# Normalised 3x3 convolution with binarised activations and weights, plus residual add

A Trainium2 kernel in raw Bass, and a series of changes to it. Each change is traced through the code, then its result is given.

The kernel handles 32 images as 16 pairs. Sync loads each pair, the tensor engine transposes it into `x_ps`, the scalar engine copies it to `x_ch` and takes three signs against `neg_thr`, and vector and Pool weigh and sum those signs into a high and a low FP16 part. Setup signs the filter five ways, solves a small least-squares system for the filter weights on the vector engine and turns the result into `w_mm` and `w_edge`. The tensor engine then accumulates each half of a pair in `conv_ps`, transposes the scaled result back, and the vector engine adds the constant and the input before the store. Each engine runs its own queue, with pairs staggered across a step loop from -2 on every queue but Pool's, and counting semaphores order every buffer between queues.

## The inputs

The reference program's inputs, by name, type and shape:

~~~text
x: float32 [32, 56, 56, 32]
L0_conv_W: float32 [3, 3, 32, 32]
L0_conv_beta: float32 [3]
L0_conv_v: float32 [3]
L0_conv_bias: float32 [3]
~~~

## The kernel

This version passes the check below.

~~~python
from contextlib import ExitStack
import concourse.bass as bass
from concourse import mybir
FP32 = mybir.dt.float32
FP16 = mybir.dt.float16
ALU = mybir.AluOpType
ACT = mybir.ActivationFunctionType
AX = mybir.AxisListType
IMAGES, H, W, C = 32, 56, 56, 32
TAPS = 3
N_ACT = 3
M_FIL = 5
PAIRS = IMAGES // 2
ROWS = 2 * H
G = 4
BLOCKS = W // G
POS = BLOCKS * ROWS
HP = H + 2
BANK = 512
HALF_BLOCKS = [range(0, 8), range(8, 14)]
PER_BANK = [4, 3]
LEAD = 4
X_SLOTS, CH_SLOTS, S_SLOTS = 6, 3, 3
WARM = 4
GRID = 2.0 ** 9
LO_SCALE = 2.0 ** 10
W_SCALE = 2.0 ** 10
ROUND = 1.5 * 2.0 ** 23
GN_EPS = 1e-5
GC = C // 2
GP = GC * (M_FIL + 1)
def preact_conv_kernel(nc, x, w, beta, v, bias, out):
    ctx = ExitStack()
    with ctx:
        def sb(name, shape, dt=FP32):
            return ctx.enter_context(nc.sbuf_tensor(name, shape, dt))
        def ps(name, shape):
            return ctx.enter_context(nc.psum_tensor(name, shape, FP32))
        def sem(name):
            return ctx.enter_context(nc.semaphore(name))
        x_nat = [sb(f"x_nat{i}", [ROWS, (W + 1) * C]) for i in range(X_SLOTS)]
        y_nat = [sb(f"y_nat{i}", [ROWS, W * C]) for i in range(2)]
        x_ch = [sb(f"x_ch{i}", [128, BLOCKS, 2, H]) for i in range(CH_SLOTS)]
        signs = [sb(f"signs{i}", [128, N_ACT, BLOCKS, 2, H], FP16) for i in range(2)]
        hi_part = [sb(f"hi_part{n}", [128, POS], FP16) for n in (1, 2)]
        lo_part = [sb(f"lo_part{n}", [128, POS], FP16) for n in (1, 2)]
        half_hi = sb("half_hi", [128, POS], FP16)
        s_even = [sb(f"s_even{i}", [128, 2, 2 * BLOCKS, HP], FP16) for i in range(S_SLOTS)]
        s_odd = [sb(f"s_odd{i}", [128, 2, 2 * BLOCKS, HP], FP16) for i in range(S_SLOTS)]
        y_ch = [sb(f"y_ch{f}", [128, len(HALF_BLOCKS[f]) * ROWS]) for f in range(2)]
        raw_stats = [sb(f"raw_stats{i}", [128, 2, 2, 6]) for i in range(2)]
        lane_stats = [sb(f"lane_stats{i}", [128, 2, 3]) for i in range(2)]
        spread_stats = [sb(f"spread_stats{i}", [128, G, 6]) for i in range(2)]
        moments = [sb(f"moments{i}", [128, 2, 2]) for i in range(2)]
        root = sb("root", [128, 2])
        inv_root = sb("inv_root", [128, 2])
        twice_dev = sb("twice_dev", [128, 3, 2])
        scaled_dev = sb("scaled_dev", [128, N_ACT, 2])
        neg_thr = [sb(f"neg_thr{i}", [128, N_ACT, 2]) for i in range(2)]
        ident = sb("ident", [128, 128])
        own_group = sb("own_group", [128, G])
        same_ch = sb("same_ch", [128, G, C])
        same_ch_row = sb("same_ch_row", [128, C])
        ones = sb("ones", [128, 128])
        eps_col = sb("eps_col", [128, 1])
        params_row = sb("params_row", [1, 3, N_ACT])
        params = sb("params", [128, 3, N_ACT])
        beta_bias = sb("beta_bias", [128, N_ACT])
        magn = sb("magn", [128, N_ACT])
        pick = sb("pick", [128, 2, N_ACT])
        order = sb("order", [128, 2, N_ACT])
        tmp = sb("tmp", [128, 9, N_ACT])
        ratio_hi = sb("ratio_hi", [128, 2])
        ratio_lo = sb("ratio_lo", [128, 2])
        w_raw = sb("w_raw", [128, TAPS, 2, C])
        filt = sb("filt", [128, TAPS, 2, C, M_FIL + 1])
        gram_prod = sb("gram_prod", [GP, M_FIL + 1, GC])
        w_stat = sb("w_stat", [128, 16])
        w_bias = sb("w_bias", [128, M_FIL])
        gram_lane = sb("gram_lane", [GP, M_FIL + 1])
        gram_spread = sb("gram_spread", [GP, M_FIL, M_FIL + 1])
        own_filter = sb("own_filter", [GP, M_FIL])
        same_col = sb("same_col", [GP, GC])
        gram = sb("gram", [128, M_FIL, M_FIL + 1])
        outer = sb("outer", [128, M_FIL, M_FIL + 1])
        neg_row = sb("neg_row", [128, M_FIL, M_FIL + 1])
        inv = sb("inv", [128, M_FIL])
        size = sb("size", [128, 3])
        w_parts = sb("w_parts", [128, TAPS * 2 * C, M_FIL])
        w_eff = sb("w_eff", [128, TAPS, 2, C])
        w_mm = sb("w_mm", [128, 3, TAPS, 2, C], FP16)
        w_edge = sb("w_edge", [128, 3, TAPS, 2, C], FP16)
        y_scale = sb("y_scale", [128, 1])
        y_const = sb("y_const", [128, 1])
        x_ps = ps("x_ps", [128, 2, BANK])
        y_ps = ps("y_ps", [128, 2, BANK])
        conv_ps = [ps(f"conv_ps{f}", [128, 2, BANK]) for f in range(2)]
        stat_ps = x_ps[:, 0, 464:464 + 6 * G]
        w_sum_ps = conv_ps[0][:, 0, 0:2]
        params_ps = conv_ps[1][:, 0, 0:3 * N_ACT]
        gram_ps = conv_ps[0][0:GP, 0, 0:GP]
        solve_ps = conv_ps[0][:, 1, 0:M_FIL * (M_FIL + 1)]
        x_left = [sem(f"x_left{i}") for i in range(X_SLOTS)]
        x_right = [sem(f"x_right{i}") for i in range(X_SLOTS)]
        x_transposed = sem("x_transposed")
        x_copied = sem("x_copied")
        lanes_ready = sem("lanes_ready")
        gathered = sem("gathered")
        moments_ready = sem("moments_ready")
        root_ready = sem("root_ready")
        inv_ready = sem("inv_ready")
        thr_ready = sem("thr_ready")
        signed = sem("signed")
        half_made = sem("half_made")
        lo_weighed = sem("lo_weighed")
        hi_made, lo_made = sem("hi_made"), sem("lo_made")
        hi_shifted = [sem(f"hi_shifted{i}") for i in range(S_SLOTS)]
        lo_shifted = [sem(f"lo_shifted{i}") for i in range(S_SLOTS)]
        conv_done = sem("conv_done")
        y_scaled = sem("y_scaled")
        y_transposed = sem("y_transposed")
        y_added = sem("y_added")
        y_stored = [sem(f"y_stored{i}") for i in range(2)]
        ident_zero, ident_ready = sem("ident_zero"), sem("ident_ready")
        same_ch_ready = sem("same_ch_ready")
        pads_ready = sem("pads_ready")
        order_ready = sem("order_ready")
        ratios_ready = sem("ratios_ready")
        divisor_ready, inverse_ready = sem("divisor_ready"), sem("inverse_ready")
        pool_vec = sem("pool_vec")
        params_loaded = sem("params_loaded")
        params_spread = sem("params_spread")
        params_ready = sem("params_ready")
        w_loaded = sem("w_loaded")
        consts_ready = sem("consts_ready")
        w_lane_stats = sem("w_lane_stats")
        w_summed = sem("w_summed")
        w_var_ready = sem("w_var_ready")
        w_root_ready = sem("w_root_ready")
        w_bias_ready = sem("w_bias_ready")
        w_signed = sem("w_signed")
        w_copied = sem("w_copied")
        corners_zero = sem("corners_zero")
        gram_made = sem("gram_made")
        gram_lanes = sem("gram_lanes")
        gram_summed = sem("gram_summed")
        w_ready = sem("w_ready")
        edge_zero, edge_ready = sem("edge_zero"), sem("edge_ready")
        y_scale_ready = sem("y_scale_ready")
        vec = sem("vec")
        x_pairs = x.rearrange("(n a) h w c -> n (a h) (w c)", a=2)
        out_pairs = out.rearrange("(n a) h w c -> n (a h) (w c)", a=2)
        IN_COLS = [slice(0, 32 * C), slice(32 * C, W * C)]
        OUT_COLS = [slice(0, 32 * C), slice(32 * C, W * C)]
        def real(q):
            return 0 <= q < PAIRS
        def half_bank(f):
            return PER_BANK[f] * ROWS
        def load_filter(eng, o):
            eng.dma_start(w_raw[C * o:C * (o + TAPS), :, o, :], w.rearrange("a k i o -> (k i) a o"))\
                .then_inc(w_loaded, 16)
        block = ctx.enter_context(nc.Block())
        @block.sync
        def _(sp):
            def load_x(q, f):
                s = q % X_SLOTS
                loaded = (x_left, x_right)[f][s]
                sp.dma_start(x_nat[s][:, IN_COLS[f]], x_pairs[q][:, IN_COLS[f]]).then_inc(loaded, 16)
                if f == 1:
                    sp.dma_start(x_nat[s][:, W * C:], x_pairs[q][:, 0:C]).then_inc(loaded, 16)
            def store(q, f):
                b = q % 2
                sp.wait_ge(y_added, 2 * q + f + 1)
                if f == 0:
                    sp.dma_start(out_pairs[q][:, C:33 * C], y_nat[b][:, 0:32 * C]).then_inc(y_stored[b], 16)
                else:
                    sp.dma_start(out_pairs[q][:, 33 * C:], y_nat[b][:, 32 * C:55 * C]).then_inc(y_stored[b], 16)
                    sp.dma_start(out_pairs[q][:, 0:C], y_nat[b][:, 55 * C:]).then_inc(y_stored[b], 16)
            def shift(q, part):
                b = q % S_SLOTS
                sp.wait_ge((hi_made, lo_made)[part], q + 1)
                done = (hi_shifted, lo_shifted)[part][b]
                sp.dma_start(s_odd[b][0:64, part], s_even[b][64:128, part]).then_inc(done, 16)
                sp.dma_start(s_odd[b][64:128, part, 0:26], s_even[b][0:64, part, 2:28]).then_inc(done, 16)
                sp.dma_start(s_odd[b][64:128, part, 26:28], s_even[b][0:64, part, 0:2]).then_inc(done, 16)
            load_filter(sp, 0)
            load_x(0, 0)
            load_x(0, 1)
            for q in range(1, X_SLOTS):
                load_x(q, 0)
                load_x(q, 1)
            for p in range(-2, PAIRS):
                if real(p):
                    store(p, 0)
                if real(p + 2):
                    shift(p + 2, 0)
                    shift(p + 2, 1)
                if real(p):
                    store(p, 1)
                    if real(p + X_SLOTS):
                        load_x(p + X_SLOTS, 0)
                        load_x(p + X_SLOTS, 1)
            for b in range(2):
                sp.wait_ge(y_stored[b], 48 * (PAIRS // 2))
        @block.gpsimd
        def _(pool):
            pool.memset(ident[:], 0.0).then_inc(ident_zero, 1)
            pool.wait_ge(ident_zero, 1)
            pool.affine_select(out=ident[:], in_=ident[:], compare_op=ALU.not_equal, fill=1.0, base=0,
                               pattern=[[-1, 128]], channel_multiplier=1).then_inc(ident_ready, 1)
            tt, ts = nc.gpsimd.tensor_tensor, nc.gpsimd.tensor_scalar
            done = {"n": 0}
            def mark(ins):
                ins.then_inc(pool_vec, 1)
                done["n"] += 1
            def link(ins):
                mark(ins)
                pool.wait_ge(pool_vec, done["n"])
            def order_beta():
                pool.wait_ge(params_ready, 1)
                mark(nc.gpsimd.tensor_copy(tmp[:, 1, :], params[:, 0, :]))
                mark(ts(tmp[:, 2, :], params[:, 1, :], 0.5, 0.5, ALU.subtract, ALU.mult))
                for n in range(N_ACT):
                    link(ts(magn[:, n:n + 1], params[:, 0, n:n + 1], -1.0, params[:, 0, n:n + 1], ALU.mult, ALU.max))
                mark(ts(tmp[:, 0, 1:2], magn[:, 1:2], magn[:, 2:3], 1.0, ALU.is_ge, ALU.mult))
                mark(ts(tmp[:, 0, 0:1], magn[:, 0:1], magn[:, 1:2], 1.0, ALU.is_ge, ALU.mult))
                link(ts(tmp[:, 0, 2:3], magn[:, 0:1], magn[:, 2:3], 1.0, ALU.is_ge, ALU.mult))
                link(tt(pick[:, 0, 0:1], tmp[:, 0, 0:1], tmp[:, 0, 2:3], ALU.mult))
                link(ts(pick[:, 1, 0:1], pick[:, 0, 0:1], -1.0, 1.0, ALU.mult, ALU.add))
                link(tt(pick[:, 0, 1:2], tmp[:, 0, 1:2], pick[:, 1, 0:1], ALU.mult))
                link(tt(pick[:, 0, 2:3], pick[:, 1, 0:1], pick[:, 0, 1:2], ALU.subtract))
                link(ts(pick[:, 1, 1:3], pick[:, 0, 1:3], -1.0, 1.0, ALU.mult, ALU.add))
                src = tmp[:, 1:3, :]
                mark(tt(tmp[:, 3:5, :], src, pick[:, 0:1, :].broadcast_to([128, 2, N_ACT]), ALU.mult))
                mark(tt(tmp[:, 5:7, 0:2], src[:, :, 1:3], pick[:, 1:2, 1:3].broadcast_to([128, 2, 2]), ALU.mult))
                link(tt(tmp[:, 7:9, 0:2], src[:, :, 0:1].broadcast_to([128, 2, 2]),
                        pick[:, 0:1, 1:3].broadcast_to([128, 2, 2]), ALU.mult))
                tt(order[:, :, 1:3], tmp[:, 5:7, 0:2], tmp[:, 7:9, 0:2], ALU.add).then_inc(order_ready, 1)
                tt(order[:, :, 0:1], tmp[:, 3:5, 0:1], tmp[:, 3:5, 1:2], ALU.add).then_inc(order_ready, 1)
                pool.wait_ge(order_ready, 2)
                tt(order[:, :, 0:1], order[:, :, 0:1], tmp[:, 3:5, 2:3], ALU.add).then_inc(order_ready, 1)
                pool.wait_ge(order_ready, 3)
            def split_ratios():
                link(ts(tmp[:, 5, 0:1], order[:, 0, 0:1], 0.0, 1.0, ALU.is_equal, ALU.mult))
                tt(tmp[:, 5, 1:2], tmp[:, 5, 0:1], order[:, 0, 0:1], ALU.add).then_inc(divisor_ready, 1)
                pool.wait_ge(inverse_ready, 1)
                link(ts(tmp[:, 6, 0:2], order[:, 0, 1:3], tmp[:, 5, 2:3], 1.0, ALU.mult, ALU.mult))
                link(ts(tmp[:, 7, 0:2], tmp[:, 6, 0:2], GRID, ROUND, ALU.mult, ALU.add))
                ts(ratio_hi[:], tmp[:, 7, 0:2], ROUND, 1.0 / GRID, ALU.subtract, ALU.mult).then_inc(ratios_ready, 1)
                pool.wait_ge(ratios_ready, 1)
                tt(ratio_lo[:], tmp[:, 6, 0:2], ratio_hi[:], ALU.subtract).then_inc(ratios_ready, 1)
                pool.wait_ge(ratios_ready, 2)
                ts(ratio_lo[:], ratio_lo[:], LO_SCALE, 1.0, ALU.mult, ALU.mult).then_inc(ratios_ready, 1)
            for b in range(S_SLOTS):
                edge = s_even[b][:].rearrange("p s r h -> p (s r) h")
                pool.memset(edge[:, :, 0], 0.0).then_inc(pads_ready, 1)
                pool.memset(edge[:, :, HP - 1], 0.0).then_inc(pads_ready, 1)
            pool.wait_ge(pads_ready, 2 * S_SLOTS)
            pool.memset(w_edge[:], 0.0).then_inc(edge_zero, 1)
            pool.wait_ge(edge_zero, 1)
            pool.wait_ge(w_loaded, 32)
            pool.tensor_copy(filt[0:96, :, 0, :, M_FIL], w_raw[0:96, :, 0, :]).then_inc(w_copied, 1)
            def thresholds(q):
                mom = moments[q % 2]
                pool.wait_ge(moments_ready, 2 * (q + 1))
                link(ts(twice_dev[:, 0, :], mom[:, :, 1], GN_EPS, 1.0, ALU.add, ALU.mult))
                pool.wait_ge(inv_ready, q + 1)
                link(tt(twice_dev[:, 1, :], twice_dev[:, 0, :], inv_root[:], ALU.mult))
                link(tt(twice_dev[:, 2, :], twice_dev[:, 1, :], root[:], ALU.add))
                link(tt(scaled_dev[:], twice_dev[:, 2:3, :].broadcast_to([128, N_ACT, 2]),
                        order[:, 1, :].unsqueeze(2).broadcast_to([128, N_ACT, 2]), ALU.mult))
                tt(neg_thr[q % 2][:], scaled_dev[:], mom[:, :, 0].unsqueeze(1).broadcast_to([128, N_ACT, 2]),
                   ALU.subtract).then_inc(thr_ready, 1)
            def weigh_low_first(q):
                pool.wait_ge(signed, 6 * q + 2)
                if q:
                    pool.wait_ge(lo_made, q)
                ts(lo_part[0][:], signs[q % 2][:, 1].rearrange("p i a h -> p (i a h)"), ratio_lo[:, 0:1], 1.0,
                   ALU.mult, ALU.mult).then_inc(lo_weighed, 1)
            def weigh_low_second(q):
                pool.wait_ge(signed, 6 * q + 4)
                pool.wait_ge(half_made, q + 1)
                ts(lo_part[1][:], signs[q % 2][:, 2].rearrange("p i a h -> p (i a h)"), ratio_lo[:, 1:2], 1.0,
                   ALU.mult, ALU.mult).then_inc(lo_weighed, 1)
            pool.wait_ge(w_copied, 1)
            pool.wait_ge(w_signed, M_FIL)
            pool.memset(filt[0:C, :, 1, :, 0:M_FIL], 0.0).then_inc(corners_zero, 1)
            pool.memset(filt[3 * C:4 * C, :, 0, :, 0:M_FIL], 0.0).then_inc(corners_zero, 1)
            pool.wait_ge(corners_zero, 2)
            order_beta()
            thresholds(0)
            split_ratios()
            pool.wait_ge(ratios_ready, 3)
            pool.wait_ge(thr_ready, 1)
            weigh_low_first(0)
            weigh_low_second(0)
            thresholds(1)
            pool.wait_ge(thr_ready, 2)
            pool.wait_ge(w_ready, 3)
            for o in range(2):
                at = slice(64 * o, 64 * (o + 1))
                pool.tensor_copy(w_edge[at, :, :, o, :], w_mm[at, :, :, o, :]).then_inc(edge_ready, 1)
            pool.wait_ge(edge_ready, 2)
            for q in range(1, PAIRS):
                weigh_low_first(q)
                weigh_low_second(q)
                if real(q + 1):
                    thresholds(q + 1)
        @block.scalar
        def _(act):
            load_filter(act, 1)
            for i, t in enumerate((beta, v, bias)):
                act.dma_start(params_row[:, i, :], t.unsqueeze(0)).then_inc(params_loaded, 16)
            def copy_in(q, f):
                k = 2 * q + f
                n = half_bank(f)
                at = HALF_BLOCKS[f].start * ROWS
                to = x_ch[q % CH_SLOTS][:].rearrange("p i a h -> p (i a h)")[:, at:at + 2 * n]
                if f == 0 and real(q - CH_SLOTS):
                    act.wait_ge(signed, 6 * (q - CH_SLOTS + 1))
                act.wait_ge(x_transposed, k + 1)
                act.activation(to.rearrange("p (b n) -> p b n", b=2), x_ps[:, :, 0:n],
                               ACT.Copy).then_inc(x_copied, 1)
            def sign(q, n):
                for a in range(2):
                    act.activation(signs[q % 2][:, n, :, a, :], x_ch[q % CH_SLOTS][:, :, a, :], ACT.Sign,
                                   bias=neg_thr[q % 2][:, n, a:a + 1]).then_inc(signed, 1)
            def take_root(q):
                act.wait_ge(moments_ready, 2 * (q + 1))
                act.activation(root[:], moments[q % 2][:, :, 1], ACT.Sqrt, bias=eps_col[:]).then_inc(root_ready, 1)
            def scale_out(p, f):
                k = 2 * p + f
                n = half_bank(f)
                act.wait_ge(conv_done, k + 1)
                if real(p - 1):
                    act.wait_ge(y_transposed, k - 1)
                act.activation(y_ch[f][:].rearrange("p (b n) -> p b n", b=2), conv_ps[f][:, :, 0:n], ACT.Copy,
                               scale=y_scale[:]).then_inc(y_scaled, 1)
            def begin_signs(q):
                act.wait_ge(thr_ready, q + 1)
                if real(q - 2):
                    act.wait_ge(hi_made, q - 1)
                    act.wait_ge(lo_weighed, 2 * (q - 1))
                sign(q, 1)
            def sign_filter(m):
                act.wait_ge(w_bias_ready, m + 1)
                act.activation(filt[:, :, :, :, m], w_raw[:], ACT.Sign, bias=w_bias[:, m:m + 1]).then_inc(w_signed, 1)
            def step(p):
                if real(p + 2):
                    sign(p + 2, 2)
                if real(p):
                    scale_out(p, 1)
                if real(p + 2):
                    sign(p + 2, 0)
                if real(p + 3):
                    take_root(p + 3)
                if real(p + LEAD):
                    copy_in(p + LEAD, 0)
                if p == -1:
                    begin_signs(2)
                    act.wait_ge(y_scale_ready, 1)
                if real(p + 1):
                    scale_out(p + 1, 0)
                if real(p + LEAD):
                    copy_in(p + LEAD, 1)
                if real(p + 3) and p != -1:
                    begin_signs(p + 3)
            act.wait_ge(w_var_ready, 1)
            act.activation(w_stat[:, 5:6], w_stat[:, 4:5], ACT.Sqrt).then_inc(w_root_ready, 1)
            for m in range(3):
                sign_filter(m)
            copy_in(0, 0)
            for m in range(3, M_FIL):
                sign_filter(m)
            copy_in(0, 1)
            act.wait_ge(consts_ready, 1)
            take_root(0)
            copy_in(1, 0)
            begin_signs(0)
            copy_in(1, 1)
            for p in range(-2, PAIRS):
                step(p)
        @block.vector
        def _(dve):
            done = {"n": 0}
            def mark(ins):
                ins.then_inc(vec, 1)
                done["n"] += 1
                return done["n"]
            def settle(n=None):
                dve.wait_ge(vec, done["n"] if n is None else n)
            def link(ins):
                mark(ins)
                settle()
            tt, ts, stt = nc.vector.tensor_tensor, nc.vector.tensor_scalar, nc.vector.scalar_tensor_tensor
            nc.vector.memset(w_raw[0:C, :, 1, :], 0.0)
            nc.vector.memset(w_raw[3 * C:4 * C, :, 0, :], 0.0)
            for i in range(2):
                mark(nc.vector.memset(lane_stats[i][:], 1.0))
            nc.vector.memset(ones[:], 1.0)
            nc.vector.memset(eps_col[:], GN_EPS).then_inc(consts_ready, 1)
            def masks():
                dve.wait_ge(ident_ready, 1)
                mark(nc.vector.reduce_sum(own_group[:], ident[:].rearrange("p (g c) -> p g c", g=G), axis=AX.X))
                n = mark(nc.vector.reduce_sum(same_ch_row[:], ident[:].rearrange("p (g c) -> p c g", g=G), axis=AX.X))
                col = ident[0:GP, 0:GP].rearrange("p (c m) -> p m c", c=GC)
                mark(nc.vector.reduce_sum(own_filter[:], col[:, 0:M_FIL], axis=AX.X))
                mark(nc.vector.reduce_sum(same_col[:], col.rearrange("p m c -> p c m"), axis=AX.X))
                settle(n)
                nc.vector.tensor_copy(same_ch[:], same_ch_row[:].unsqueeze(1).broadcast_to([128, G, C]))\
                    .then_inc(same_ch_ready, 1)
            def filter_lanes():
                dve.wait_ge(w_loaded, 32)
                link(nc.vector.bn_stats(w_stat[0:96, 6:12], w_raw[0:96, :, 0, :]))
                link(nc.vector.bn_aggr(w_stat[0:96, 0:2], w_stat[0:96, 6:12]))
                link(tt(w_stat[0:96, 2:3], w_stat[0:96, 0:1], w_stat[0:96, 0:1], ALU.mult))
                tt(w_stat[0:96, 1:2], w_stat[0:96, 1:2], w_stat[0:96, 2:3], ALU.add).then_inc(w_lane_stats, 1)
            def filter_var():
                dve.wait_ge(w_summed, 1)
                link(ts(w_stat[:, 12:14], w_sum_ps, 1.0 / 96, None, ALU.mult))
                link(tt(w_stat[:, 3:4], w_stat[:, 12:13], w_stat[:, 12:13], ALU.mult))
                tt(w_stat[:, 4:5], w_stat[:, 13:14], w_stat[:, 3:4], ALU.subtract).then_inc(w_var_ready, 1)
            def filter_bias():
                dve.wait_ge(w_root_ready, 1)
                dve.wait_ge(w_var_ready, 1)
                link(nc.vector.reciprocal(w_stat[:, 14:15], w_stat[:, 5:6]))
                link(tt(w_stat[:, 14:15], w_stat[:, 14:15], w_stat[:, 4:5], ALU.mult))
                link(tt(w_stat[:, 15:16], w_stat[:, 14:15], w_stat[:, 5:6], ALU.add))
                for m in range(M_FIL):
                    u = -1.0 + m * 2.0 / (M_FIL - 1)
                    stt(w_bias[:, m:m + 1], w_stat[:, 15:16], 0.5 * u, w_stat[:, 12:13],
                        ALU.mult, ALU.subtract).then_inc(w_bias_ready, 1)
            def filter_gram():
                dve.wait_ge(gram_made, 1)
                link(tt(gram_prod[:], gram_ps.rearrange("p (c m) -> p m c", c=GC),
                        same_col[:].unsqueeze(1).broadcast_to([GP, M_FIL + 1, GC]), ALU.mult))
                link(nc.vector.reduce_sum(gram_lane[:], gram_prod[:], axis=AX.X))
                tt(gram_spread[:], own_filter[:].unsqueeze(2).broadcast_to([GP, M_FIL, M_FIL + 1]),
                   gram_lane[:].unsqueeze(1).broadcast_to([GP, M_FIL, M_FIL + 1]), ALU.mult).then_inc(gram_lanes, 1)
            def eliminate(m):
                r = M_FIL - 1 - m
                mark(nc.vector.reciprocal(inv[:, m:m + 1], gram[:, m, m:m + 1]))
                if r:
                    mark(tt(outer[:, m + 1:, m + 1:],
                            gram[:, m, m + 1:M_FIL].unsqueeze(2).broadcast_to([128, r, r + 1]),
                            gram[:, m, m + 1:].unsqueeze(1).broadcast_to([128, r, r + 1]), ALU.mult))
                settle()
                if r:
                    mark(stt(gram[:, m + 1:, m + 1:], outer[:, m + 1:, m + 1:], inv[:, m:m + 1],
                             gram[:, m + 1:, m + 1:], ALU.mult, ALU.subtract))
                n = done["n"]
                mark(ts(neg_row[:, m, m + 1:], gram[:, m, m + 1:], inv[:, m:m + 1], -1.0, ALU.mult, ALU.mult))
                settle(n)
            neg_alpha = neg_row[:, :, M_FIL]
            def substitute():
                settle()
                for m in range(M_FIL - 1, 0, -1):
                    link(stt(neg_alpha[:, 0:m], neg_row[:, 0:m, m], neg_alpha[:, m:m + 1], neg_alpha[:, 0:m],
                             ALU.mult, ALU.add))
            def filter_parts():
                neg_w = w_eff[:].rearrange("p a o c -> p (a o c)")
                fl = filt[:].rearrange("p a o c m -> p (a o c) m")[:, :, 0:M_FIL]
                dve.wait_ge(corners_zero, 2)
                mark(stt(w_stat[:, 6:11], neg_alpha, -1.0, neg_alpha, ALU.mult, ALU.max))
                link(tt(w_parts[:], fl, neg_alpha.unsqueeze(1).broadcast_to([128, TAPS * 2 * C, M_FIL]), ALU.mult))
                mark(nc.vector.reduce_sum(size[:, 0:1], w_stat[:, 6:11], axis=AX.X))
                link(nc.vector.reduce_sum(neg_w, w_parts[:], axis=AX.X))
                link(nc.vector.reciprocal(size[:, 1:2], size[:, 0:1]))
                link(ts(size[:, 2:3], size[:, 1:2], -W_SCALE, None, ALU.mult))
                dve.wait_ge(order_ready, 3)
                ts(y_scale[:], size[:, 0:1], order[:, 0, 0:1], 1.0 / W_SCALE, ALU.mult, ALU.mult)\
                    .then_inc(y_scale_ready, 1)
                wm = [w_mm[:, i].rearrange("p a o c -> p (a o c)") for i in range(3)]
                ts(wm[0], neg_w, size[:, 2:3], None, ALU.mult).then_inc(w_ready, 1)
                dve.wait_ge(w_ready, 1)
                stt(wm[1], neg_w, size[:, 2:3], wm[0], ALU.mult, ALU.subtract).then_inc(w_ready, 1)
                ts(wm[2], wm[0], 1.0 / LO_SCALE, None, ALU.mult).then_inc(w_ready, 1)
                mark(tt(beta_bias[:], params[:, 0, :], params[:, 2, :], ALU.mult))
                link(nc.vector.reduce_sum(w_stat[:, 0:1], neg_alpha, axis=AX.X))
                link(nc.vector.reduce_sum(w_stat[:, 1:2], beta_bias[:], axis=AX.X))
                mark(stt(y_const[:], w_stat[:, 0:1], -1.0, w_stat[:, 1:2], ALU.mult, ALU.mult))
            def flat(q, n):
                return signs[q % 2][:, n].rearrange("p i a h -> p (i a h)")
            def rows(t):
                return t[:].rearrange("p (r h) -> p r h", h=H)
            def inner(q, part):
                return s_even[q % S_SLOTS][:, part, :, 1:1 + H]
            def add_x(p, f):
                k = 2 * p + f
                n = PER_BANK[f] * 128
                at = OUT_COLS[f].start
                b = p % 2
                dve.wait_ge(y_transposed, k + 1)
                if f == 0 and real(p - 2):
                    dve.wait_ge(y_stored[b], 48 * (p // 2))
                stt(y_nat[b][:, at:at + 2 * n].rearrange("p (b n) -> p b n", b=2), y_ps[0:ROWS, :, 0:n],
                    y_const[0:ROWS, :],
                    x_nat[p % X_SLOTS][:, C + at:C + at + 2 * n].rearrange("p (b n) -> p b n", b=2),
                    ALU.add, ALU.add).then_inc(y_added, 1)
            def lane_moments(q, f):
                dve.wait_ge(x_copied, 2 * q + f + 1)
                i = HALF_BLOCKS[f]
                for a in range(2):
                    mark(nc.vector.bn_stats(raw_stats[q % 2][:, a, f, :],
                                            x_ch[q % CH_SLOTS][:, i.start:i.stop, a, :]))
            def spread_lanes(q):
                b = q % 2
                settle()
                for a in range(2):
                    mark(nc.vector.bn_aggr(lane_stats[b][:, a, 1:3],
                                           raw_stats[b][:, a].rearrange("p i s -> p (i s)")))
                settle()
                tt(spread_stats[b][:], own_group[:].unsqueeze(2).broadcast_to([128, G, 6]),
                   lane_stats[b][:].rearrange("p a s -> p (a s)").unsqueeze(1).broadcast_to([128, G, 6]),
                   ALU.mult).then_inc(lanes_ready, 1)
            def pair_moments(q):
                dve.wait_ge(gathered, q + 1)
                st = stat_ps.rearrange("p (g a s) -> p g a s", g=G, a=2)
                for a in range(2):
                    nc.vector.bn_aggr(moments[q % 2][:, a, :], st[:, :, a, :]).then_inc(moments_ready, 1)
            def invert_root(q):
                dve.wait_ge(root_ready, q + 1)
                if q:
                    dve.wait_ge(thr_ready, q)
                nc.vector.reciprocal(inv_root[:], root[:]).then_inc(inv_ready, 1)
            def weigh_high(q):
                dve.wait_ge(signed, 6 * q + 2)
                mark(ts(hi_part[0][:], flat(q, 1), ratio_hi[:, 0:1], None, ALU.mult))
                dve.wait_ge(signed, 6 * q + 4)
                mark(ts(hi_part[1][:], flat(q, 2), ratio_hi[:, 1:2], None, ALU.mult))
            def sum_half(q):
                settle()
                tt(half_hi[:], hi_part[0][:], hi_part[1][:], ALU.add).then_inc(half_made, 1)
            def sum_high(q):
                dve.wait_ge(half_made, q + 1)
                dve.wait_ge(signed, 6 * q + 6)
                if real(q - S_SLOTS):
                    dve.wait_ge(conv_done, 2 * (q - S_SLOTS) + 2)
                tt(inner(q, 0), rows(half_hi), signs[q % 2][:, 0].rearrange("p i a h -> p (i a) h"), ALU.add)\
                    .then_inc(hi_made, 1)
            def sum_low(q):
                dve.wait_ge(lo_weighed, 2 * (q + 1))
                tt(inner(q, 1), rows(lo_part[0]), rows(lo_part[1]), ALU.add).then_inc(lo_made, 1)
            def step(p):
                q, r, t = p + 2, p + 3, p + LEAD
                if real(q):
                    weigh_high(q)
                    sum_half(q)
                if real(p):
                    add_x(p, 0)
                if real(r):
                    pair_moments(r)
                if real(q):
                    sum_high(q)
                if real(r):
                    invert_root(r)
                if real(p):
                    add_x(p, 1)
                if real(q):
                    sum_low(q)
                if p == -2:
                    filter_parts()
                if real(t):
                    lane_moments(t, 0)
                    lane_moments(t, 1)
                    spread_lanes(t)
            filter_lanes()
            masks()
            filter_var()
            filter_bias()
            dve.wait_ge(params_spread, 1)
            nc.vector.tensor_copy(params[:].rearrange("p i n -> p (i n)"), params_ps).then_inc(params_ready, 1)
            lane_moments(0, 0)
            lane_moments(0, 1)
            spread_lanes(0)
            filter_gram()
            pair_moments(0)
            invert_root(0)
            dve.wait_ge(gram_summed, 1)
            link(nc.vector.tensor_copy(gram[:], solve_ps.rearrange("p (m n) -> p m n", m=M_FIL)))
            eliminate(0)
            eliminate(1)
            dve.wait_ge(divisor_ready, 1)
            nc.vector.reciprocal(tmp[:, 5, 2:3], tmp[:, 5, 1:2]).then_inc(inverse_ready, 1)
            lane_moments(1, 0)
            eliminate(2)
            lane_moments(1, 1)
            spread_lanes(1)
            eliminate(3)
            eliminate(4)
            substitute()
            dve.wait_ge(ratios_ready, 3)
            dve.wait_ge(pads_ready, 2 * S_SLOTS)
            for p in range(-2, PAIRS):
                step(p)
        @block.tensor
        def _(pe):
            def bring_in(q, f):
                k = 2 * q + f
                s = q % X_SLOTS
                if f == 0:
                    pe.wait_ge(x_left[s], 16 * (q // X_SLOTS + 1))
                else:
                    pe.wait_ge(x_right[s], 32 * (q // X_SLOTS + 1))
                if k:
                    pe.wait_ge(x_copied, k)
                for j, i in enumerate(HALF_BLOCKS[f]):
                    at = (j % PER_BANK[f]) * ROWS
                    last = nc.tensor.transpose(x_ps[:, j // PER_BANK[f], at:at + ROWS],
                                               x_nat[s][:, 128 * i:128 * (i + 1)], ident[0:ROWS, 0:ROWS])
                last.then_inc(x_transposed, 1)
            def gather_lanes(q):
                pe.wait_ge(lanes_ready, q + 1)
                if q:
                    pe.wait_ge(moments_ready, 2 * q)
                nc.tensor.matmul(stat_ps, same_ch[:].rearrange("p g c -> p (g c)"),
                                 spread_stats[q % 2][:].rearrange("p g s -> p (g s)"),
                                 start=True, stop=True).then_inc(gathered, 1)
            PRODUCTS = [(0, 0), (0, 1), (1, 2)]
            def convolve(p, f):
                b = p % S_SLOTS
                if f == 0:
                    pe.wait_ge(hi_made, p + 1)
                    pe.wait_ge(hi_shifted[b], 48 * (p // S_SLOTS + 1))
                if real(p - 1):
                    pe.wait_ge(y_scaled, 2 * (p - 1) + f + 1)
                if p == 0 and f == 1:
                    pe.wait_ge(edge_ready, 2)
                for j in range(2):
                    n = PER_BANK[f]
                    r0 = 2 * (HALF_BLOCKS[f].start + j * n)
                    at_edge = f == 1 and j == 1
                    m = n - 1 if at_edge else n
                    low, high = conv_ps[f][0:64, j], conv_ps[f][64:128, j]
                    for i, (part, kind) in enumerate(PRODUCTS):
                        if f == 0 and j == 0 and part == 1:
                            pe.wait_ge(lo_made, p + 1)
                            pe.wait_ge(lo_shifted[b], 48 * (p // S_SLOTS + 1))
                        if p == 0 and f == 0 and j == 0:
                            pe.wait_ge(w_ready, i + 1)
                        for t in range(TAPS):
                            first, end = i == 0 and t == 0, i == 2 and t == TAPS - 1
                            wt = w_mm[:, kind, t].rearrange("p o c -> p (o c)")
                            last = nc.tensor.matmul(low[:, 0:n * ROWS], wt,
                                                    s_even[b][:, part, r0:r0 + 2 * n, t:t + H],
                                                    start=first, stop=end)
                            last = nc.tensor.matmul(high[:, 0:m * ROWS], wt,
                                                    s_odd[b][:, part, r0:r0 + 2 * m, t:t + H],
                                                    start=first, stop=end and not at_edge)
                            if at_edge:
                                we = w_edge[:, kind, t].rearrange("p o c -> p (o c)")
                                last = nc.tensor.matmul(high[:, m * ROWS:n * ROWS], we,
                                                        s_odd[b][:, part, r0 + 2 * m:r0 + 2 * n, t:t + H],
                                                        start=False, stop=end)
                last.then_inc(conv_done, 1)
            def bring_out(p, f):
                k = 2 * p + f
                pe.wait_ge(y_scaled, k + 1)
                if k:
                    pe.wait_ge(y_added, k)
                for j in range(len(HALF_BLOCKS[f])):
                    at = (j % PER_BANK[f]) * 128
                    last = nc.tensor.transpose(y_ps[0:ROWS, j // PER_BANK[f], at:at + 128],
                                               y_ch[f][:, j * ROWS:(j + 1) * ROWS], ident[:])
                last.then_inc(y_transposed, 1)
            def step(p):
                if real(p):
                    convolve(p, 1)
                    bring_out(p, 0)
                if p == -1:
                    pe.wait_ge(hi_made, 1)
                    for _ in range(WARM):
                        nc.tensor.matmul(y_ps[:, 1, 0:128], ones[:], ones[:], start=True, stop=True)
                if real(p + LEAD):
                    bring_in(p + LEAD, 0)
                if real(p + 3) and p != -1:
                    gather_lanes(p + 3)
                if real(p + 1):
                    convolve(p + 1, 0)
                if p == -1:
                    gather_lanes(2)
                if real(p):
                    bring_out(p, 1)
                if real(p + LEAD):
                    bring_in(p + LEAD, 1)
            pe.wait_ge(w_lane_stats, 1)
            pe.wait_ge(consts_ready, 1)
            nc.tensor.matmul(w_sum_ps, ones[0:96, :], w_stat[0:96, 0:2], start=True, stop=True)\
                .then_inc(w_summed, 1)
            pe.wait_ge(params_loaded, 48)
            nc.tensor.matmul(params_ps, ones[0:1, :], params_row[:].rearrange("p i n -> p (i n)"),
                             start=True, stop=True).then_inc(params_spread, 1)
            pe.wait_ge(ident_ready, 1)
            bring_in(0, 0)
            bring_in(0, 1)
            pe.wait_ge(w_signed, M_FIL)
            pe.wait_ge(w_copied, 1)
            pe.wait_ge(w_var_ready, 1)
            for a in range(TAPS):
                for h in range(C // GC):
                    col = slice(GC * h, GC * (h + 1))
                    fc = filt[0:96, a, 0, col, :].rearrange("p c m -> p (c m)")
                    last = nc.tensor.matmul(gram_ps, fc, fc, start=a + h == 0,
                                            stop=(a + 1) * (h + 1) == TAPS * (C // GC))
            last.then_inc(gram_made, 1)
            pe.wait_ge(same_ch_ready, 1)
            gather_lanes(0)
            pe.wait_ge(gram_lanes, 1)
            nc.tensor.matmul(solve_ps, ones[0:GP, :], gram_spread[:].rearrange("p m n -> p (m n)"),
                             start=True, stop=True).then_inc(gram_summed, 1)
            pe.wait_ge(moments_ready, 2)
            bring_in(1, 0)
            bring_in(1, 1)
            for p in range(-2, PAIRS):
                step(p)
_INS = ["x", "L0_conv_W", "L0_conv_beta", "L0_conv_v", "L0_conv_bias"]
def kernel(**inputs):
    import numpy as np
    import concourse.bacc as bacc
    from concourse.bass_utils import run_bass_kernel_spmd
    nc = bacc.Bacc("TRN2", target_bir_lowering=False, num_devices=1)
    arrays, args = {}, []
    for name in _INS:
        a = np.ascontiguousarray(inputs[name])
        arrays[f"in_{name}"] = a
        args.append(nc.dram_tensor(f"in_{name}", a.shape, mybir.dt.from_np(a.dtype), kind="ExternalInput").ap())
    out = nc.dram_tensor("out_0", inputs["x"].shape, FP32, kind="ExternalOutput").ap()
    preact_conv_kernel(nc, *args, out)
    r = run_bass_kernel_spmd(nc, [arrays], core_ids=[0])
    return r.results[0]["out_0"]
~~~

## The check

Each version is built for the chip and then run in the instruction-level simulator with its race detector on. The run must end, and the outputs must be finite and agree with the reference within bounds. A version can fail by a data race (a PSUM bank conflict among them), a semaphore race, a deadlock, NaN or inf, wrong values, a read of memory that it has not written, or a refusal by the build. The simulator fills memory that was never written with NaN and refuses most reads of bytes that still belong to an earlier tile.

## Change 1, to the kernel above

~~~diff
--- before.py
+++ after.py
@@ -63,7 +63,6 @@
         same_ch_row = sb("same_ch_row", [128, C])
         ones = sb("ones", [128, 128])
         eps_col = sb("eps_col", [128, 1])
-        params_row = sb("params_row", [1, 3, N_ACT])
         params = sb("params", [128, 3, N_ACT])
         beta_bias = sb("beta_bias", [128, N_ACT])
         magn = sb("magn", [128, N_ACT])
@@ -97,7 +96,6 @@
         conv_ps = [ps(f"conv_ps{f}", [128, 2, BANK]) for f in range(2)]
         stat_ps = x_ps[:, 0, 464:464 + 6 * G]
         w_sum_ps = conv_ps[0][:, 0, 0:2]
-        params_ps = conv_ps[1][:, 0, 0:3 * N_ACT]
         gram_ps = conv_ps[0][0:GP, 0, 0:GP]
         solve_ps = conv_ps[0][:, 1, 0:M_FIL * (M_FIL + 1)]
         x_left = [sem(f"x_left{i}") for i in range(X_SLOTS)]
@@ -129,8 +127,7 @@
         divisor_ready, inverse_ready = sem("divisor_ready"), sem("inverse_ready")
         pool_vec = sem("pool_vec")
         params_loaded = sem("params_loaded")
-        params_spread = sem("params_spread")
-        params_ready = sem("params_ready")
+        bias_loaded = sem("bias_loaded")
         w_loaded = sem("w_loaded")
         consts_ready = sem("consts_ready")
         w_lane_stats = sem("w_lane_stats")
@@ -217,7 +214,7 @@
                 mark(ins)
                 pool.wait_ge(pool_vec, done["n"])
             def order_beta():
-                pool.wait_ge(params_ready, 1)
+                pool.wait_ge(params_loaded, 32)
                 mark(nc.gpsimd.tensor_copy(tmp[:, 1, :], params[:, 0, :]))
                 mark(ts(tmp[:, 2, :], params[:, 1, :], 0.5, 0.5, ALU.subtract, ALU.mult))
                 for n in range(N_ACT):
@@ -260,6 +257,9 @@
             pool.wait_ge(edge_zero, 1)
             pool.wait_ge(w_loaded, 32)
             pool.tensor_copy(filt[0:96, :, 0, :, M_FIL], w_raw[0:96, :, 0, :]).then_inc(w_copied, 1)
+            order_beta()
+            split_ratios()
+            pool.wait_ge(ratios_ready, 3)
             def thresholds(q):
                 mom = moments[q % 2]
                 pool.wait_ge(moments_ready, 2 * (q + 1))
@@ -287,11 +287,7 @@
             pool.memset(filt[0:C, :, 1, :, 0:M_FIL], 0.0).then_inc(corners_zero, 1)
             pool.memset(filt[3 * C:4 * C, :, 0, :, 0:M_FIL], 0.0).then_inc(corners_zero, 1)
             pool.wait_ge(corners_zero, 2)
-            order_beta()
             thresholds(0)
-            split_ratios()
-            pool.wait_ge(ratios_ready, 3)
-            pool.wait_ge(thr_ready, 1)
             weigh_low_first(0)
             weigh_low_second(0)
             thresholds(1)
@@ -309,8 +305,9 @@
         @block.scalar
         def _(act):
             load_filter(act, 1)
-            for i, t in enumerate((beta, v, bias)):
-                act.dma_start(params_row[:, i, :], t.unsqueeze(0)).then_inc(params_loaded, 16)
+            act.dma_start(params[:, 1, :], v.partition_broadcast(128)).then_inc(params_loaded, 16)
+            act.dma_start(params[:, 0, :], beta.partition_broadcast(128)).then_inc(params_loaded, 16)
+            act.dma_start(params[:, 2, :], bias.partition_broadcast(128)).then_inc(bias_loaded, 16)
             def copy_in(q, f):
                 k = 2 * q + f
                 n = half_bank(f)
@@ -376,8 +373,8 @@
             act.wait_ge(consts_ready, 1)
             take_root(0)
             copy_in(1, 0)
+            copy_in(1, 1)
             begin_signs(0)
-            copy_in(1, 1)
             for p in range(-2, PAIRS):
                 step(p)
         @block.vector
@@ -475,6 +472,8 @@
                 dve.wait_ge(w_ready, 1)
                 stt(wm[1], neg_w, size[:, 2:3], wm[0], ALU.mult, ALU.subtract).then_inc(w_ready, 1)
                 ts(wm[2], wm[0], 1.0 / LO_SCALE, None, ALU.mult).then_inc(w_ready, 1)
+                dve.wait_ge(bias_loaded, 16)
+                dve.wait_ge(params_loaded, 32)
                 mark(tt(beta_bias[:], params[:, 0, :], params[:, 2, :], ALU.mult))
                 link(nc.vector.reduce_sum(w_stat[:, 0:1], neg_alpha, axis=AX.X))
                 link(nc.vector.reduce_sum(w_stat[:, 1:2], beta_bias[:], axis=AX.X))
@@ -568,20 +567,18 @@
             masks()
             filter_var()
             filter_bias()
-            dve.wait_ge(params_spread, 1)
-            nc.vector.tensor_copy(params[:].rearrange("p i n -> p (i n)"), params_ps).then_inc(params_ready, 1)
             lane_moments(0, 0)
             lane_moments(0, 1)
             spread_lanes(0)
             filter_gram()
             pair_moments(0)
+            dve.wait_ge(divisor_ready, 1)
+            nc.vector.reciprocal(tmp[:, 5, 2:3], tmp[:, 5, 1:2]).then_inc(inverse_ready, 1)
             invert_root(0)
             dve.wait_ge(gram_summed, 1)
             link(nc.vector.tensor_copy(gram[:], solve_ps.rearrange("p (m n) -> p m n", m=M_FIL)))
             eliminate(0)
             eliminate(1)
-            dve.wait_ge(divisor_ready, 1)
-            nc.vector.reciprocal(tmp[:, 5, 2:3], tmp[:, 5, 1:2]).then_inc(inverse_ready, 1)
             lane_moments(1, 0)
             eliminate(2)
             lane_moments(1, 1)
@@ -687,9 +684,6 @@
             pe.wait_ge(consts_ready, 1)
             nc.tensor.matmul(w_sum_ps, ones[0:96, :], w_stat[0:96, 0:2], start=True, stop=True)\
                 .then_inc(w_summed, 1)
-            pe.wait_ge(params_loaded, 48)
-            nc.tensor.matmul(params_ps, ones[0:1, :], params_row[:].rearrange("p i n -> p (i n)"),
-                             start=True, stop=True).then_inc(params_spread, 1)
             pe.wait_ge(ident_ready, 1)
             bring_in(0, 0)
             bring_in(0, 1)
~~~

The change loads `params` by three partition-broadcast DMAs instead of through a matmul, computes `order_beta` and `split_ratios` earlier, drops a `thr_ready` wait, and moves a reciprocal and `copy_in(1, 1)` forward. Two things are to be checked: whether `params_loaded` and `bias_loaded` cover every read of `params`, and whether the `divisor_ready` and `inverse_ready` waits can both be met in the new order.

`order_beta` reads rows 0 and 1 of `params` behind `pool.wait_ge(params_loaded, 32)`. Two DMAs feed that semaphore, 16 each, so 32 needs both in full; the Trainium skill's page "DMA: Bandwidth & Descriptors" says that only the full increment means the data has landed. Row 2 has its own `bias_loaded`. The `beta_bias` product reads rows 0 and 2 after `bias_loaded` 16 and `params_loaded` 32. Every read is covered.

Pool runs `order_beta()` and `split_ratios()` right after the copy that raises `w_copied`, so `divisor_ready` needs only finished loads and Pool's own counts. The vector queue reaches its `divisor_ready` wait after `pair_moments(0)`, for which Pool owes only `ident_ready` and `w_copied`, both raised earlier. Its reciprocal raises `inverse_ready`, and `split_ratios` ends before `thresholds(0)` asks for `inv_ready`.

Without the `thr_ready` wait, `weigh_low_first(0)` still waits for `signed` 2, which follows `thr_ready` 1. `copy_in(1, 1)` needs `x_transposed` 4, whose transposes wait for `x_copied` 3 from `copy_in(1, 0)`.

Verdict: it passes the check.

Result: the version passed the check.

## Change 2, to the kernel above

~~~diff
--- before.py
+++ after.py
@@ -376,8 +376,8 @@
             act.wait_ge(consts_ready, 1)
             take_root(0)
             copy_in(1, 0)
+            copy_in(1, 1)
             begin_signs(0)
-            copy_in(1, 1)
             for p in range(-2, PAIRS):
                 step(p)
         @block.vector
@@ -459,17 +459,20 @@
                              ALU.mult, ALU.add))
             def filter_parts():
                 neg_w = w_eff[:].rearrange("p a o c -> p (a o c)")
-                fl = filt[:].rearrange("p a o c m -> p (a o c) m")[:, :, 0:M_FIL]
+                fl = [filt[:, :, :, :, m].rearrange("p a o c -> p (a o c)") for m in range(M_FIL)]
                 dve.wait_ge(corners_zero, 2)
                 mark(stt(w_stat[:, 6:11], neg_alpha, -1.0, neg_alpha, ALU.mult, ALU.max))
-                link(tt(w_parts[:], fl, neg_alpha.unsqueeze(1).broadcast_to([128, TAPS * 2 * C, M_FIL]), ALU.mult))
+                link(ts(neg_w, fl[0], neg_alpha[:, 0:1], None, ALU.mult))
                 mark(nc.vector.reduce_sum(size[:, 0:1], w_stat[:, 6:11], axis=AX.X))
-                link(nc.vector.reduce_sum(neg_w, w_parts[:], axis=AX.X))
-                link(nc.vector.reciprocal(size[:, 1:2], size[:, 0:1]))
-                link(ts(size[:, 2:3], size[:, 1:2], -W_SCALE, None, ALU.mult))
+                link(stt(neg_w, fl[1], neg_alpha[:, 1:2], neg_w, ALU.mult, ALU.add))
+                mark(nc.vector.reciprocal(size[:, 1:2], size[:, 0:1]))
                 dve.wait_ge(order_ready, 3)
                 ts(y_scale[:], size[:, 0:1], order[:, 0, 0:1], 1.0 / W_SCALE, ALU.mult, ALU.mult)\
                     .then_inc(y_scale_ready, 1)
+                link(stt(neg_w, fl[2], neg_alpha[:, 2:3], neg_w, ALU.mult, ALU.add))
+                mark(ts(size[:, 2:3], size[:, 1:2], -W_SCALE, None, ALU.mult))
+                link(stt(neg_w, fl[3], neg_alpha[:, 3:4], neg_w, ALU.mult, ALU.add))
+                link(stt(neg_w, fl[4], neg_alpha[:, 4:5], neg_w, ALU.mult, ALU.add))
                 wm = [w_mm[:, i].rearrange("p a o c -> p (a o c)") for i in range(3)]
                 ts(wm[0], neg_w, size[:, 2:3], None, ALU.mult).then_inc(w_ready, 1)
                 dve.wait_ge(w_ready, 1)
~~~

The change moves `copy_in(1, 1)` ahead of `begin_signs(0)` and has `filter_parts` build `neg_w` by accumulating one filter at a time, interleaved with the `size` computations. Two things are to be checked: whether every read of `neg_w` and `size` follows a wait covering its last write, and whether `copy_in(1, 1)` gets its `x_transposed` count without any sign from `begin_signs(0)`.

`link` marks an operation and then waits for `vec` to reach every mark so far. The five writes of `neg_w`, from `fl[0]` to `fl[4]`, are all `link` calls, so each `stt` reads a finished `neg_w`, and `wm[0]` reads the fifth. `size[:, 0:1]` is marked before the `fl[1]` link, whose wait covers it before the reciprocal and `y_scale` read it. `size[:, 1:2]` is marked before the `fl[2]` link and read after it. `size[:, 2:3]` is marked before the `fl[3]` link and read only by the `wm` lines. `corners_zero` 2 is awaited first, and Pool raises it after `w_signed` 5, so `filt` is complete. All reads are covered, and the sum has the same five terms.

`copy_in(1, 1)` waits for `x_transposed` 4. `bring_in(1, 1)` raises it after `x_right[1]` 32 and `x_copied` 3, the latter from `copy_in(1, 0)`. Earlier on the tensor queue stand `gram_lanes` 1, `moments_ready` 2 and `x_copied` 2, all raised by work that waits for nothing from `begin_signs(0)`. `copy_in(1, 1)` fills `x_ch[1]` for the first time, so `begin_signs(0)` owes it nothing.

Verdict: it passes the check.

Result: the version passed the check.

## Change 3, on top of change 1

~~~diff
--- before.py
+++ after.py
@@ -698,12 +698,11 @@
                                             stop=(a + 1) * (h + 1) == TAPS * (C // GC))
             last.then_inc(gram_made, 1)
             pe.wait_ge(same_ch_ready, 1)
+            bring_in(1, 0)
             gather_lanes(0)
             pe.wait_ge(gram_lanes, 1)
             nc.tensor.matmul(solve_ps, ones[0:GP, :], gram_spread[:].rearrange("p m n -> p (m n)"),
                              start=True, stop=True).then_inc(gram_summed, 1)
-            pe.wait_ge(moments_ready, 2)
-            bring_in(1, 0)
             bring_in(1, 1)
             for p in range(-2, PAIRS):
                 step(p)
~~~

The change moves `bring_in(1, 0)` ahead of `gather_lanes(0)` and removes the tensor queue's wait for `moments_ready` to reach 2 before it. Two things are to be checked: whether the transposes into `x_ps` leave `stat_ps` intact until `pair_moments(0)` has read it, and whether `bring_in(1, 0)` gets its `x_copied` count without anything that `gather_lanes(0)` releases.

`stat_ps` is `x_ps[:, 0, 464:464 + 6 * G]`, columns 464 to 487 of bank 0. `bring_in(1, 0)` puts four blocks of 112 in each bank, columns 0 to 447, and `bring_in(1, 1)` three, columns 0 to 335, so no byte is shared. The matmul of `gather_lanes(0)` follows the first set in bank 0 with `start=True`; the Trainium skill's page "PSUM — Partial Sum Buffer" says that this clears written bits and not data, and that matmuls complete in program order, so the transposed halves stay readable.

The bank is shared, so accesses must not overlap in time. The scalar queue runs `take_root(0)`, with its wait for `moments_ready` 2, before `copy_in(1, 0)`. That copy's read and its `x_copied` 3 therefore come after `pair_moments(0)`, and `bring_in(1, 1)` waits for `x_copied` 3. `stat_ps` is read undisturbed.

`bring_in(1, 0)` waits for `x_left[1]` 16 and `x_copied` 2. The copies of pair 0 raise the latter ahead of `take_root(0)`, from transposes already issued, so nothing that `gather_lanes(0)` releases is needed.

Verdict: it passes the check.

Result: the version passed the check.

## Change 4, on top of change 1

~~~diff
--- before.py
+++ after.py
@@ -334,7 +334,7 @@
                 act.activation(y_ch[f][:].rearrange("p (b n) -> p b n", b=2), conv_ps[f][:, :, 0:n], ACT.Copy,
                                scale=y_scale[:]).then_inc(y_scaled, 1)
             def begin_signs(q):
-                act.wait_ge(thr_ready, q + 1)
+                act.wait_ge(thr_ready, 3 * (q + 1))
                 if real(q - 2):
                     act.wait_ge(hi_made, q - 1)
                     act.wait_ge(lo_weighed, 2 * (q - 1))
@@ -353,8 +353,10 @@
                     take_root(p + 3)
                 if real(p + LEAD):
                     copy_in(p + LEAD, 0)
+                    copy_in(p + LEAD, 1)
+                if real(p + 3):
+                    begin_signs(p + 3)
                 if p == -1:
-                    begin_signs(2)
                     act.wait_ge(y_scale_ready, 1)
                 if real(p + 1):
                     scale_out(p + 1, 0)
~~~

The change makes `begin_signs` wait for `thr_ready` at `3 * (q + 1)` and adds calls of `copy_in(p + LEAD, 1)` and `begin_signs(p + 3)` earlier in the scalar `step`, keeping the later calls. Two things are to be checked: whether each half and pair is still copied and signed exactly once, and whether `thresholds` raises `thr_ready` to the count awaited.

In a scalar `step`, `copy_in(p + LEAD, 1)` now appears before and after `scale_out(p + 1, 0)`, and `begin_signs(p + 3)` does so too unless `p` is -1. Each pair copied there raises `x_copied` three times instead of two, and each pair begun twice raises `signed` eight times instead of six. That is a fault, but it lies inside `step`, and the scalar queue must first pass `begin_signs(0)` ahead of the loop.

`thresholds(q)` raises `thr_ready` once, in its last `tt`. `begin_signs(0)` now waits for 3. Pool runs `thresholds(0)`, bringing the count to 1, and goes on to `weigh_low_first(0)`, which waits for `signed` 2. `thresholds(1)` stands behind that call.

The two increments of `signed` come from `sign(0, 1)`, inside `begin_signs(0)` after its wait. The scalar queue needs `thr_ready` 3 and has 1; Pool needs `signed` 2 and has 0. The vector queue's `weigh_high(0)` waits for `signed` 2 as well, and the tensor queue's `bring_in(2, 1)` waits for `x_copied` 5 with 4 raised, since `copy_in(2, 0)` lies in the first `step`. No queue can move.

Verdict: it deadlocks.

Result: the version deadlocked.

~~~text
DeadlockException: Deadlock detected!
simulate(): machine quiescent with 51 timeline(s) still parked — deadlock:
  core 0 I-1235: parked on SemWait { wait: SyncWait { sync_type: semaphore, id: 120, ant_name: Some("signed"), wait_mode: sem_ge_imm, wait_value: Some(2), wait_reg: None }, receive_overhead_ns: 7 }
  core 0 I-1237: parked on DeviceAcquire { device: Engine { engine: DVE, component: WAIT_STAGE }, role: OTHER, parts: DeviceParts { mask: 65535, mode: 0 } }
  core 0 I-1239: parked on DeviceAcquire { device: Engine { engine: DVE, component: WAIT_STAGE }, role: OTHER, parts: DeviceParts { mask: 65535, mode: 0 } }
  core 0 I-1241: parked on DeviceAcquire { device: Engine { engine: DVE, component: WAIT_STAGE }, role: OTHER, parts: DeviceParts { mask: 65535, mode: 0 } }
[cut]
~~~

## Change 5, to the kernel above

~~~diff
--- before.py
+++ after.py
@@ -337,7 +337,7 @@
                 act.activation(y_ch[f][:].rearrange("p (b n) -> p b n", b=2), conv_ps[f][:, :, 0:n], ACT.Copy,
                                scale=y_scale[:]).then_inc(y_scaled, 1)
             def begin_signs(q):
-                act.wait_ge(thr_ready, q + 1)
+                act.wait_ge(thr_ready, 3 * (q + 1))
                 if real(q - 2):
                     act.wait_ge(hi_made, q - 1)
                     act.wait_ge(lo_weighed, 2 * (q - 1))
@@ -356,15 +356,13 @@
                     take_root(p + 3)
                 if real(p + LEAD):
                     copy_in(p + LEAD, 0)
+                    copy_in(p + LEAD, 1)
+                if real(p + 3):
+                    begin_signs(p + 3)
                 if p == -1:
-                    begin_signs(2)
                     act.wait_ge(y_scale_ready, 1)
                 if real(p + 1):
                     scale_out(p + 1, 0)
-                if real(p + LEAD):
-                    copy_in(p + LEAD, 1)
-                if real(p + 3) and p != -1:
-                    begin_signs(p + 3)
             act.wait_ge(w_var_ready, 1)
             act.activation(w_stat[:, 5:6], w_stat[:, 4:5], ACT.Sqrt).then_inc(w_root_ready, 1)
             for m in range(3):
~~~

The change makes `begin_signs` wait for `thr_ready` at `3 * (q + 1)` and moves `copy_in(p + LEAD, 1)` and `begin_signs(p + 3)` ahead of `scale_out(p + 1, 0)` in the scalar `step`. Two things are to be checked: whether `thresholds` raises `thr_ready` to the count awaited, and whether `x_transposed` for `copy_in(p + LEAD, 1)` can arrive before `scale_out(p + 1, 0)` runs.

`thresholds(q)` ends in one `tt` with `.then_inc(thr_ready, 1)`, so after pair `q` the count is `q + 1`. `begin_signs(0)` waits for 3. Pool brings the count to 1 in `thresholds(0)`, completes `split_ratios()`, and then waits in `weigh_low_first(0)` for `signed` 2, ahead of `thresholds(1)`. Those two increments come from `sign(0, 1)`, which follows the wait for 3 in `begin_signs(0)`. Scalar waits for Pool at `thr_ready` 1, and Pool waits for scalar at `signed` 0.

`copy_in(1, 1)` stands after `begin_signs(0)`, so `x_copied` stays at 3. The vector queue's `lane_moments(1, 1)` and the tensor queue's `bring_in(2, 0)` both wait for 4, and everything stops.

For the moved copy, `bring_in(p + LEAD, 1)` stands on the tensor queue behind `convolve(p + 1, 0)` and `bring_out(p, 1)`. The highest `y_scaled` count they await is `2p + 2`, from `scale_out(p, 1)` earlier in the same scalar step, while `scale_out(p + 1, 0)` raises `2p + 3`. That move closes no circle; the threshold count does, before any `step` begins.

Verdict: it deadlocks.

Result: the version deadlocked.

~~~text
DeadlockException: Deadlock detected!
simulate(): machine quiescent with 45 timeline(s) still parked — deadlock:
  core 0 I-1113: parked on SemWait { wait: SyncWait { sync_type: semaphore, id: 113, ant_name: Some("x_copied"), wait_mode: sem_ge_imm, wait_value: Some(4), wait_reg: None }, receive_overhead_ns: 7 }
  core 0 I-1114: parked on DeviceAcquire { device: Engine { engine: DVE, component: WAIT_STAGE }, role: OTHER, parts: DeviceParts { mask: 65535, mode: 0 } }
  core 0 I-1116: parked on DeviceAcquire { device: Engine { engine: DVE, component: WAIT_STAGE }, role: OTHER, parts: DeviceParts { mask: 65535, mode: 0 } }
  core 0 I-1117: parked on DeviceAcquire { device: Engine { engine: DVE, component: WAIT_STAGE }, role: OTHER, parts: DeviceParts { mask: 65535, mode: 0 } }
[cut]
~~~
